# A change to a kernel

A Trainium2 kernel in raw Bass. Each change is traced through the code before it is run; then its result is given, and at the end why.

## The inputs

From the reference program:

~~~python
kernel_name = 'mk_recurrent_d2_jaxref_r8_7c6531'
~~~

The reference program's inputs, by name, type and shape:

~~~text
L0_attn_qkv: float32 [1, 2048, 128]
L0_attn_Wq: float32 [128, 128]
L0_attn_bq: float32 [128]
L0_attn_Wk: float32 [128, 32]
L0_attn_bk: float32 [32]
L0_attn_Wv: float32 [128, 32]
L0_attn_bv: float32 [32]
L0_attn_Wo: float32 [128, 128]
L0_attn_bo: float32 [128]
L0_attn_slopes: float32 [16]
L0_ffn_norm_weight: float32 [128]
L0_ffn_router_weight: float32 [16, 128]
L0_ffn_router_bias: float32 [16]
L0_ffn_fc1_weight: float32 [16, 512, 128]
L0_ffn_fc1_bias: float32 [16, 512]
L0_ffn_fc2_weight: float32 [16, 128, 512]
L0_ffn_fc2_bias: float32 [16, 128]
L1_attn_W_rvk: float32 [384, 128]
L1_attn_W_out: float32 [128, 128]
L1_attn_time_decay: float32 [128]
L1_attn_time_first: float32 [128]
L1_ffn_gate_w: float32 [128, 8]
L1_ffn_gate_b: float32 [8]
L1_ffn_w1: float32 [8, 128, 512]
L1_ffn_b1: float32 [8, 512]
L1_ffn_w2: float32 [8, 512, 128]
L1_ffn_b2: float32 [8, 128]
L1_ffn_ws1: float32 [128, 512]
L1_ffn_bs1: float32 [512]
L1_ffn_ws2: float32 [512, 128]
L1_ffn_bs2: float32 [128]
~~~

## The kernel

This version passes the check below. Parts that the changes do not touch are left out, as marked.

~~~python
import concourse.bass as bass
import numpy as np
from concourse import mybir
from contextlib import ExitStack
F32, BF16, U32 = mybir.dt.float32, mybir.dt.bfloat16, mybir.dt.uint32
ALU, ACT, AX = mybir.AluOpType, mybir.ActivationFunctionType, mybir.AxisListType
T, D, P = 2048, 128, 128
TT = T // P
QC = 512
NCH = T // QC
TPC = QC // P
EPS = 1e-5
H, KVH, DH = 16, 4, 8
G = H // KVH
SCALE = float(DH) ** -0.5
BLK = 32
BIAS_ROWS = 8
KROWS = 3 * BLK
HIDDEN = -1e30
E0, F0 = 16, 512
CAP = T // E0
FT = F0 // P
# ... lines 23 to 28 stand in the diff
TOPK_FROM, TOPK_EVERY, TOKENS_TAKE, QUADS_PER_STEP = 20, 2, 9, 0.9
NEG_BIG = -1e38
# ... lines 31 to 58 left out
        for _ in range(min(n, n_max - done)):
# ... lines 60 to 85 left out
        for at, step in list(late):
# ... lines 87 to 104 left out
MAX_BANKS = (0, 1, 7)
SIDE = ("v", "route", "turn_max", "turn_out", "routeT", "token_of", "fc1", "take", "hidden", "fc2", "y", "wT", "attnT", "s0", "xn1")
def two_layers(nc, x_d, Wq_d, bq_d, Wk_d, bk_d, Wv_d, bv_d, Wo_d, bo_d, slopes_d, nw_d, rw_d, rb_d, fc1_d, fc1b_d,
# ... lines 108 to 114 left out
    with ExitStack() as ctx:
        def sb(name, shape, dt=F32):
            return ctx.enter_context(nc.sbuf_tensor(name, shape, dt))
        def sem(name):
            return ctx.enter_context(nc.semaphore(name))
        def scratch(name, shape, dt=F32):
            return nc.dram_tensor(name, shape, dt, kind="Internal").ap()
        bank = [ctx.enter_context(nc.psum_tensor(f"bank{i}", [P, QC], F32)) for i in range(8)]
        q_parts_d = scratch("q_parts_d", (NCH, 3, D, QC), BF16)
        k_parts_d = scratch("k_parts_d", (NCH, 3, KVH * DH, QC), BF16)
        bias_d = scratch("bias_d", (NCH, 6, 3, H, QC), BF16)
        rows_d = scratch("rows_d", (4, T), BF16)
# ... lines 127 to 137 stand in the diff
        routeT = sb("routeT", [P, TT * ACCW])
# ... lines 139 to 156 left out
        hid_bias = sb("hid_bias", [P, E0 * FT + E1 * FT + FT])
        ident = sb("ident", [P, P])
# ... lines 159 to 162 left out
        zeros = sb("zeros", [P, ACCW])
# ... lines 164 to 172 left out
        probs = sb("probs", [P, TT, E0])
# ... lines 174 to 183 stand in the diff
        in_segment = sb("in_segment", [CAP, E0], U32)
        token_f = sb("token_f", [CAP, E0])
        token_of = sb("token_of", [CAP, E0], U32)
        part_max = sb("part_max", [P, 3, G, TPC, NCH])
        neg_max = sb("neg_max", [P, 2, G * TPC])
        max_part = sb("max_part", [G * TPC, 2, 3, P], BF16)
# ... lines 190 to 197 stand in the diff
        gb_rows = sb("gb_rows", [P, E1])
        decay = sb("decay", [D, 1])
# ... lines 200 to 206 stand in the diff
            v = arena[:, lo:lo + n]
            return v if len(shape) == 1 else v.rearrange("p (a b) -> p a b", a=shape[0])
        q_f, q_rest = part(0, 2, QC), part(1024, 2, QC)
        q_part = part(2048, 1536).bitcast(BF16).rearrange("p (i a t) -> p i a t", i=2, a=3)
        KD = KVH * DH
        k_f, k_rest = part(3584, 2, QC)[0:KD], part(4608, 2, QC)[0:KD]
        k_part = part(5632, 1536)[0:KD].bitcast(BF16).rearrange("p (i a t) -> p i a t", i=2, a=3)
# ... lines 214 to 220 stand in the diff
        fc1_raw, fc2_raw = part(6144, 2, F0), part(7168, 2, F0)
        fc1T, fc2T = part(8192, F0), part(9216, F0)
        wrvk_raw, wout_raw = part(6144, 3, P), part(6528, P)
# ... lines 224 to 229 left out
        lay1 = q_stack[:, :, :, :].rearrange("p c h t -> p (c h t)").bitcast(F32)
        lay1k = k_stack[:, :, :].rearrange("p h t -> p (h t)").bitcast(F32)
        w1 = lay1[:, 0:4096].rearrange("p (e f) -> p e f", e=E1)
        w2 = lay1[:, 4096:8192].rearrange("p (e f) -> p e f", e=E1 * FT)
        ws1 = lay1[:, 8192:8704]
        ws2 = lay1[:, 8704:9216].rearrange("p (e f) -> p e f", e=FT)
# ... lines 236 to 241 stand in the diff
        v_T = part(4096, T)
# ... lines 243 to 250 stand in the diff
        slope_rest = sb("slope_rest", [H, 2])
# ... lines 252 to 255 left out
        hi_b = routeT[0:H, 384:432].bitcast(BF16).rearrange("p (n a b) -> p n a b", n=2, a=3)
        lo_b = routeT[0:H, 512:896].bitcast(BF16).rearrange("p (n a b) -> p n a b", n=2, a=3)
        by_segment = routeT[0:NCH * E0, 0:QC]
# ... lines 259 to 264 stand in the diff
        weights_in = sem("weights_in")
# ... lines 266 to 323 left out
        sums_in = sem("sums_in")
# ... lines 325 to 330 stand in the diff
        rvk_ready = sem("rvk_ready")
        gate_ps = sem("gate_ps")
        gate_diff_ready = sem("gate_diff_ready")
        gate_exp_ready = sem("gate_exp_ready")
# ... lines 335 to 342 stand in the diff
        y1_read = sem("y1_read")
        decay_ready = sem("decay_ready")
        w_ready = sem("w_ready")
        exps_wanted = sem("exps_wanted")
        exps_ready = sem("exps_ready")
        rwkv_ready = sem("rwkv_ready")
        s1_ps = sem("s1_ps")
        silu1_ready = sem("silu1_ready")
        x2_ready = sem("x2_ready")
        x2_out = sem("x2_out")
        dve_step = sem("dve_step")
# ... lines 354 to 361 stand in the diff
            def load_x(i):
# ... lines 363 to 391 left out
            for dst, src in loads:
                sp.dma_start(dst, src).then_inc(weights_in, 16)
            for c in range(NCH):
# ... lines 395 to 416 left out
                sp.wait_ge(bias_out[c], 32)
# ... lines 418 to 423 stand in the diff
                sp.dma_start(fc1_raw[:, e % 2, :].rearrange("p (a d) -> p a d", a=FT),
# ... lines 425 to 430 left out
            for kind, n in order:
# ... lines 432 to 453 left out
                elif kind == "f0":
                    sp.wait_ge(scattered, 16 * E0)
# ... lines 456 to 467 stand in the diff
                sp.dma_start(out_v[:, TPC * i:TPC * (i + 1), :], x[:, TPC * i:TPC * (i + 1), :]).then_inc(x2_out, 16)
            sp.wait_ge(x2_out, 16 * NCH)
        @block.gpsimd
        def _(pool):
            steps = [0]
            def link(ins):
                steps[0] += 1
                ins.then_inc(pool_step, 1)
                pool.wait_ge(pool_step, steps[0])
# ... lines 477 to 479 left out
            def positions(out, step, mult):
                return pool.iota(out, pattern=[[step, out.shape[1]]], base=0, channel_multiplier=mult,
                                 allow_small_or_imprecise_dtypes=True)
            link(pool.memset(ident[:, :], 0.0))
            pool.affine_select(out=ident[:, :], in_=ident[:, :], compare_op=ALU.not_equal, fill=1.0, base=0,
                               pattern=[[-1, P]], channel_multiplier=1).then_inc(ident_ready, 1)
            positions(i_hi, P, 0)
            positions(i_lo, 1, 0).then_inc(positions_ready, 1)
            pool.memset(minus_half[:, :], -0.5)
            for n in range(NCH):
# ... lines 490 to 498 left out
                elif n == 1:
# ... lines 500 to 505 left out
                    pool.tensor_copy(ident_b[:, :], ident[:, :]).then_inc(consts_ready, 1)
                elif n == 2:
                    pool.wait_ge(const_rows_out, 16)
                    for a in range(3):
# ... lines 510 to 512 left out
                        pool.dma_start(k_stack[r + 2:r + 8, :, :],
                                       rows_d[2:3, :].unsqueeze(1).broadcast_to([6, KVH, T])).then_inc(const_in, 16)
# ... lines 515 to 524 left out
            pool.memset(combine[:, :, :], 1.0)
            positions(iota8[:, :], 1, 0)
# ... lines 527 to 532 stand in the diff
            pool.wait_ge(xn_ready, TT)
            pool.wait_ge(rrms_ready, 1)
            link(pool.tensor_tensor(x_route, xn[:, :, :], nw_rows[:, :].unsqueeze(1).broadcast_to([P, TT, D]),
# ... lines 536 to 545 left out
            for kind, n in order:
                if kind == "token_of":
                    pool.wait_ge(side_read, side_at["token_of", 0])
                    for e in range(E0):
                        pool.indirect_dma_start(
                            in_segment[:, e:e + 1], None, cand_at_d,
                            bass.IndirectOffsetOnAxis(ap=row_of[:, e:e + 1], axis=0)).then_inc(in_segment_in, 16)
# ... lines 553 to 556 left out
                elif kind == "gather":
                    if n >= BATCH:
                        pool.wait_ge(side_read, side_at["y", n - BATCH])
                    pool.indirect_dma_start(
                        taken[:, n % BATCH, :], None, table_d,
                        bass.IndirectOffsetOnAxis(ap=token_of[:, n:n + 1], axis=0)).then_inc(taken_in[n % BATCH], 16)
                elif kind == "scatter":
# ... lines 564 to 566 left out
                    pool.indirect_dma_start(
                        sums_d, bass.IndirectOffsetOnAxis(ap=token_of[:, n:n + 1], axis=0), weighted[:, n % 2, :], None,
                        compute_op=ALU.add).then_inc(scattered, 16)
                elif kind == "s0":
# ... lines 571 to 576 stand in the diff
            def link(ins):
                steps[0] += 1
                ins.then_inc(act_step, 1)
                act.wait_ge(act_step, steps[0])
            def bias_hi(c):
                if c >= 2:
                    act.wait_ge(bias_out[c - 2], 32)
                for n in range(2):
                    last = act.activation(
                        hi_w[:, c % 2, n].rearrange("h a (i t) -> h a i t", i=TPC),
                        hi_b[:, n, :, TPC * c:TPC * (c + 1)].unsqueeze(3).broadcast_to([H, 3, TPC, P]), ACT.Copy)
                last.then_inc(hi_ready, 1)
            for c in range(NCH):
                act.wait_ge(turned_ps, c + 1)
                act.activation(xnT[:, QC * c:QC * (c + 1)], bank[c % 2][:, :], ACT.Copy).then_inc(xnT_ready, 1)
# ... lines 592 to 597 left out
                last.then_inc(q_f_ready, 1)
# ... lines 599 to 601 left out
                last.then_inc(k_f_ready, 1)
# ... lines 603 to 617 left out
            def evacuate(kind, n, out, in_):
                act.wait_ge(side_ps, side_at[kind, n])
                act.activation(out, in_, ACT.Copy).then_inc(side_read, 1)
            for kind, n in order:
# ... lines 622 to 629 left out
                elif kind == "pv" and n == last_quad[quads[n][0]]:
# ... lines 631 to 634 left out
                    act.activation(out_sb[:, k % 2, :], bank[5][:, :], ACT.Copy).then_inc(out_sb_ready, 1)
                elif kind == "route":
                    act.wait_ge(shifted_ready, 1)
                    act.activation(probs[:, :, :], probs[:, :, :], ACT.Exp).then_inc(exp0_ready, 1)
# ... lines 639 to 646 left out
                elif kind == "gelu":
                    act.wait_ge(side_read, side_at["hidden", BATCH * (n + 1) - 1])
# ... lines 649 to 655 stand in the diff
                elif kind == "attnT":
# ... lines 657 to 659 left out
            for n in range(3):
                for i in range(NCH):
                    act.wait_ge(rvk_ps, NCH * n + i + 1)
                    dst = (k_T, v_T, r_T)[n][:, QC * i:QC * (i + 1)]
# ... lines 664 to 666 left out
            act.activation(w_col[:, :], decay[:, :], ACT.Exp).then_inc(w_ready, 1)
            act.wait_ge(gate_diff_ready, 1)
            act.activation(sm1[:, 1, :], sm1[:, 0, :], ACT.Exp).then_inc(gate_exp_ready, 1)
            for i in range(NCH):
# ... lines 671 to 694 stand in the diff
            def link(ins):
                steps[0] += 1
                ins.then_inc(dve_step, 1)
                dve.wait_ge(dve_step, steps[0])
            def settle(s, n):
                dve.wait_ge(s, n)
            def stats(tiles):
                for t in tiles:
                    last = dve.bn_stats(bn[:, t, :], x[:, t, :])
                link(last)
                for t in tiles:
                    last = dve.bn_aggr(mv[:, t, :], bn[:, t, :])
                last.then_inc(stats_ready, 1)
# ... lines 708 to 897 left out
            link(dve.tensor_tensor(gates1[:, :, :], bank[6][:, 0:TT * E1].rearrange("p (a e) -> p a e", a=TT),
                                   gb_rows[:, :].unsqueeze(1).broadcast_to([P, TT, E1]), ALU.add))
# ... lines 900 to 968 stand in the diff
                dve.tensor_tensor(x[:, ts, :], x[:, ts, :], xn[:, ts, :], ALU.add).then_inc(x2_ready, 1)
        @block.tensor
        def _(pe):
            pe.wait_ge(ident_ready, 1)
            for c in range(NCH):
                if c >= 2:
                    pe.wait_ge(xnT_ready, c - 1)
                for a in range(TPC):
                    t = TPC * c + a
                    pe.wait_ge(xn_ready, t + 1)
                    mm = pe.transpose(bank[c % 2][:, P * a:P * (a + 1)], xn[:, t, :], ident[:, :])
                mm.then_inc(turned_ps, 1)
# ... lines 981 to 986 left out
                pe.matmul(bank[2 + c % 2][:, :], Wqp[:, :], xnT[:, ts], start=True, stop=True).then_inc(q_ps, 1)
                pe.matmul(bank[4 + c % 2][0:KD, :], Wkp[:, :], xnT[:, ts], start=True, stop=True).then_inc(k_ps, 1)
            pe.wait_ge(weights_in, 16 * N_WEIGHTS)
            pe.transpose(bank[6][:, 0:E0], rw[:, :], ident[0:E0, 0:E0]).then_inc(bias_turned, 1)
            nb = hid_bias_in.shape[0]
            pe.transpose(bank[7][:, 0:nb], hid_bias_in[:, :], ident[0:nb, 0:nb]).then_inc(bias_turned, 1)
# ... lines 993 to 1067 left out
            for kind, n in order:
# ... lines 1069 to 1083 left out
                elif kind == "exp":
# ... lines 1085 to 1098 left out
                    mm.then_inc(exp_ps, 1)
                elif kind == "pv":
# ... lines 1101 to 1106 left out
                    for j in range(G):
                        mm = pe.matmul(bank[5][BLK * j:BLK * (j + 1), lo:QC], v_aug[:, kt, g, :],
                                       probsT[:, (G * n + j) % NP, lo:QC], start=(kt == 0),
                                       stop=(kt == TPC * (c + 1) - 1))
                    mm.then_inc(pv_done, 1)
                elif kind in SIDE:
                    side(kind, n)
            pe.wait_ge(side_read, len(side_at))
            for t in range(TT):
# ... lines 1116 to 1122 stand in the diff
                    if u >= 2:
# ... lines 1124 to 1170 stand in the diff
                    mm = pe.matmul(bank[i][:, P * a:P * (a + 1)], tmp[:, P * t:P * (t + 1)], wT[:, 3, :],
                                   start=True, stop=True)
                mm.then_inc(s1_ps, 1)
# ... lines 1174 to 1197 left out
~~~

## The check

Each version is built for the chip and then run in the instruction-level simulator with its race detector on. The run must end, and the outputs must be finite and agree with the reference within bounds. A version can fail by a data race, a semaphore race, a deadlock, NaN or inf, wrong values, a read of memory that it has not written, or a refusal by the build. The simulator fills memory that was never written with NaN and refuses most reads of bytes that still belong to an earlier tile.

## Change 1, to the kernel above

~~~diff
--- before.py
+++ after.py
@@ -23,6 +23,9 @@
 TAB = D + E0
 ACCW = D + 1
 E1, F1 = 8, 512
+NT1 = (2 * T + E1 * (P - 1)) // P
+PER_LOAD = 3
+ROW = D + E1 + 1
 LOWEST = -3.0e38
 BATCH = 4
 ROUNDS = CAP // 8
@@ -127,11 +130,14 @@
         table_d = scratch("table_d", (T, TAB))
         cand_val_d = scratch("cand_val_d", (E0, NCH, CAP))
         cand_at_d = scratch("cand_at_d", (E0 * NCH * CAP, 1), U32)
+        rows1_d = scratch("rows1_d", (NT1 * P, ROW))
+        acc_d = [scratch(f"acc_d{i}", (T + P, D)) for i in range(2)]
         sums_d = scratch("sums_d", (T, ACCW))
         q_stack = sb("q_stack", [P, NCH, H, QC], BF16)
         k_stack = sb("k_stack", [P, KVH, T], BF16)
         x = sb("x", [P, TT, D])
-        xn = sb("xn", [P, TT, D])
+        xrow = sb("xrow", [P, TT, ROW])
+        xn = xrow[:, :, 0:D]
         xnT = sb("xnT", [P, T])
         v_aug = sb("v_aug", [P, TT, KVH, BLK])
         arena = sb("arena", [P, 16384])
@@ -174,10 +180,6 @@
         row_max = sb("row_max", [P, TT])
         row_sum = sb("row_sum", [P, TT])
         top8 = sb("top8", [NCH * E0, 8])
-        top_at = sb("top_at", [E0, CAP], U32)
-        top_at_f = sb("top_at_f", [E0, CAP])
-        past = sb("past", [E0, CAP])
-        segment_f = sb("segment_f", [E0, CAP])
         list_start = sb("list_start", [E0, 1])
         row_of = sb("row_of", [CAP, E0], U32)
         segment_of = sb("segment_of", [CAP, E0])
@@ -190,8 +192,6 @@
         max_rest = sb("max_rest", [G * TPC, 2, P])
         out_rec = sb("out_rec", [P, TPC, G])
         gates1 = sb("gates1", [P, TT, E1])
-        top1 = sb("top1", [P, TT, 8])
-        top1_at = sb("top1_at", [P, TT, 8], U32)
         combine = sb("combine", [P, TT, E1 + 1])
         b2_all = sb("b2_all", [E1 + 1, D])
         gw = sb("gw", [D, E1])
@@ -200,7 +200,20 @@
         w_col = sb("w_col", [D, 1])
         first = sb("first", [D, 1])
         sm1 = sb("sm1", [P, 4, TT])
-        hot = sb("hot", [P, 2, TT, E1])
+        before = sb("before", [P, P])
+        all_ones = sb("all_ones", [P, P])
+        not_first = sb("not_first", [P, E1, TT])
+        multiples = sb("multiples", [P, TT])
+        tiles_of = sb("tiles_of", [P, E1])
+        tiles_to = sb("tiles_to", [P, E1])
+        slot_of = sb("slot_of", [P, 2, TT], U32)
+        tile_number = sb("tile_number", [1, NT1])
+        expert_f = sb("expert_f", [1, NT1])
+        expert_of = sb("expert_of", [1, NT1], mybir.dt.int32)
+        token_number = sb("token_number", [P, TT])
+        unused_row = sb("unused_row", [P, ROW])
+        add_to = sb("add_to", [P, NT1], U32)
+        gate1 = sb("gate1", [P, NT1])
         iota8 = sb("iota8", [P, E1])
         def part(lo, *shape):
             n = int(np.prod(shape))
@@ -214,7 +227,7 @@
         shared = part(7168, 3072)[0:H].bitcast(BF16).rearrange("p (n a t) -> p n a t", n=4, a=3)
         hi_w = part(10240, 3072)[0:H].bitcast(BF16).rearrange("p (i n a t) -> p i n a t", i=2, n=2, a=3)
         x_route = part(14336, TT, D)
-        fc2b = xn[0:1, :, :].rearrange("p a d -> p (a d)")
+        fc2b = xrow[0:1, :, :].rearrange("p a d -> p (a d)")[:, 0:E0 * D]
         NP = 8
         probsT = part(0, NP, QC)
         out_tok = part(4096, TT, D)
@@ -236,6 +249,15 @@
         PP = lay1[:, 9216:9216 + T + 1]
         AA = lay1[:, 11272:11272 + T + 1]
         BB = lay1[:, 13328:13328 + T + 1]
+        n = TT * E1
+        at = [13336 + n * i for i in range(13)]
+        chosen, slot = (lay1[:, a:a + n].rearrange("p (a e) -> p a e", a=TT) for a in at[0:2])
+        tile_sum, sum_to = (lay1[:, a:a + n].rearrange("p (e a) -> p e a", e=E1) for a in at[2:4])
+        weighed = lay1[:, at[4]:at[4] + 2 * n].rearrange("p (n a e) -> p n a e", n=2, a=TT)
+        past_end = lay1[0:1, at[6]:at[6] + NT1 * E1].rearrange("p (j e) -> p j e", e=E1)
+        hot = lay1[:, at[9]:at[9] + 2 * n].rearrange("p (n a e) -> p n a e", n=2, a=TT)
+        top1 = lay1[:, at[11]:at[11] + n].rearrange("p (a e) -> p a e", a=TT)
+        top1_at = lay1[:, at[12]:at[12] + n].bitcast(U32).rearrange("p (a e) -> p a e", a=TT)
         r_T, k_T = lay1k[:, 0:T], lay1k[:, T:2 * T]
         NHS = 8
         hid1 = part(0, NHS, QC)
@@ -243,8 +265,15 @@
         keep_w, add_w = part(6144, T), part(8192, T)
         old_w, new_w = part(10240, T), part(12288, T)
         tmp = part(14336, T)
-        combineT = tmp[0:E1 + 1, :]
         tmp2 = routeT[:, 0:T]
+        combineT = tmp2[0:E1 + 1, :]
+        RG = 3
+        rows1 = lay1[:, 15384:15384 + 2 * PER_LOAD * ROW].rearrange("p (i w) -> p i w", w=ROW)
+        w1_now = xnT[:, 0:RG * F1].rearrange("p (i f) -> p i f", i=RG)
+        tileT = xnT[:, RG * F1:RG * (F1 + P)].rearrange("p (i f) -> p i f", i=RG)
+        hid_t = part(0, RG, F1)
+        y_t = part(RG * F1, 4, D)
+        acc_in = [part(6144, T), part(8192, T)]
         moe = v_aug[:, :, :, :].rearrange("p a b c -> p (a b c)")
         moe_t = moe.rearrange("p (a b) -> p a b", a=TT)
         wT = sb("wT", [P, 4, P])
@@ -259,6 +288,8 @@
         cand_val = routeT[0:NCH * E0, QC:QC + CAP]
         cand_at = routeT[0:NCH * E0, QC + CAP:QC + 2 * CAP].bitcast(U32)
         routes = routeT[0:E0, 768:768 + NCH * CAP]
+        top_at_f, past, segment_f, top_at = (routeT[0:E0, 1280 + CAP * i:1280 + CAP * (i + 1)] for i in range(4))
+        top_at = top_at.bitcast(U32)
         const_rows = routeT[0:TT, 1024:1280].bitcast(BF16).rearrange("p (n b) -> p n b", n=4)
         x_in = [sem(f"x_in{i}") for i in range(NCH)]
         wqk_in = sem("wqk_in")
@@ -325,6 +356,7 @@
         f0_ready = sem("f0_ready")
         silu0_ready = sem("silu0_ready")
         x1_ready = sem("x1_ready")
+        shared_in = sem("shared_in")
         lay1_in = sem("lay1_in")
         wT_in = sem("wT_in")
         rvk_ps = sem("rvk_ps")
@@ -335,8 +367,28 @@
         combine_ready = sem("combine_ready")
         combine_turned = sem("combine_turned")
         combineT_ready = sem("combineT_ready")
-        moe_bias_ps = sem("moe_bias_ps")
-        moe_bias_read = sem("moe_bias_read")
+        prefix_ps = sem("prefix_ps")
+        consts1_ready = sem("consts1_ready")
+        unused_ready = sem("unused_ready")
+        slots_ready = sem("slots_ready")
+        chosen_ready = sem("chosen_ready")
+        experts_known = sem("experts_known")
+        rows1_clear = sem("rows1_clear")
+        acc_clear = sem("acc_clear")
+        dispatched = sem("dispatched")
+        rows1_in = [sem(f"rows1_in{i}") for i in range(2)]
+        w1_now_ready = sem("w1_now_ready")
+        tile_turned = sem("tile_turned")
+        tileT_ready = sem("tileT_ready")
+        gate1_ready = sem("gate1_ready")
+        hid_t_ps = sem("hid_t_ps")
+        hid_t_biased = sem("hid_t_biased")
+        hid_t_ready = sem("hid_t_ready")
+        y_t_ps = sem("y_t_ps")
+        y_t_ready = sem("y_t_ready")
+        added = [sem(f"added{i}") for i in range(2)]
+        acc_in_ready = sem("acc_in_ready")
+        moe_ready = sem("moe_ready")
         hid1_ps = sem("hid1_ps")
         hid1_ready = sem("hid1_ready")
         y1_ps = sem("y1_ps")
@@ -354,8 +406,10 @@
         pool_step = sem("pool_step")
         act_step = sem("act_step")
         block = ctx.enter_context(nc.Block())
-        units1 = [(e, c) for e in range(E1 + 1) for c in range(NCH)]
         N_WEIGHTS = 17
+        MIX_PER_TILE = 2
+        expert_bias = hid_bias[:, E0 * FT:(E0 + E1) * FT].rearrange("p (e a) -> p e a", e=E1)
+        HB, YB = (0, 1, 4), (2, 3, 5)
         @block.sync
         def _(sp):
             x_v = x_d[0].rearrange("(a p) d -> p a d", p=P)
@@ -418,6 +472,12 @@
                 for a in range(3):
                     sp.dma_start(q_stack[BLK * a:BLK * a + 6, c, :, :].rearrange("n h t -> n (h t)"),
                                  bias_d[c, :, a].rearrange("n h t -> n (h t)")).then_inc(stack_in[c], 16)
+            sp.wait_ge(unused_ready, 1)
+            sp.dma_start(rows1_d.rearrange("(j p) w -> p j w", p=P),
+                         unused_row[:, :].unsqueeze(1).broadcast_to([P, NT1, ROW])).then_inc(rows1_clear, 16)
+            for i in range(2):
+                sp.dma_start(acc_d[i].rearrange("(a p) d -> p a d", p=P),
+                             zeros[:, 0:D].unsqueeze(1).broadcast_to([P, TT + 1, D])).then_inc(acc_clear, 16)
             sp.wait_ge(x_route_ready, 1)
             sp.dma_start(fc2b, fc2b_d.rearrange("(o e) d -> o (e d)", o=1)).then_inc(fc2b_in, 16)
             def load_fc1(e):
@@ -456,12 +516,24 @@
                     sp.dma_start(routeT[:, :].rearrange("p (a w) -> p a w", a=TT),
                                  sums_d.rearrange("(a p) w -> p a w", p=P)).then_inc(sums_in, 16)
             sp.wait_ge(pv_done, len(quads))
-            lay1_loads = [
-                (ws1, ws1_d), (w1, w1_d.rearrange("e d f -> d e f")),
-                (ws2, ws2_d.rearrange("(a p) d -> p a d", p=P)), (w2, w2_d.rearrange("e (a p) d -> p (e a) d", p=P)),
-            ]
-            for dst, src in lay1_loads:
-                sp.dma_start(dst, src).then_inc(lay1_in, 16)
+            sp.dma_start(ws1, ws1_d).then_inc(shared_in, 16)
+            sp.dma_start(ws2, ws2_d.rearrange("(a p) d -> p a d", p=P)).then_inc(shared_in, 16)
+            sp.dma_start(w1, w1_d.rearrange("e d f -> d e f")).then_inc(lay1_in, 16)
+            sp.dma_start(w2, w2_d.rearrange("e (a p) d -> p (e a) d", p=P)).then_inc(lay1_in, 16)
+            sp.wait_ge(dispatched, 16 * 2 * TT)
+            for i in range(NT1 // PER_LOAD):
+                if i >= 2:
+                    sp.wait_ge(gate1_ready, PER_LOAD * (i - 1))
+                    sp.wait_ge(tile_turned, PER_LOAD * (i - 1))
+                sp.dma_start(rows1[:, PER_LOAD * (i % 2):PER_LOAD * (i % 2 + 1), :],
+                             rows1_d[P * PER_LOAD * i:P * PER_LOAD * (i + 1), :].rearrange("(j p) w -> p j w", p=P)
+                             ).then_inc(rows1_in[i % 2], 16)
+            sp.wait_ge(rwkv_ready, 1)
+            for i in range(2):
+                sp.wait_ge(added[i], 16 * len(range(i, NT1, 2)))
+            for i in range(2):
+                sp.dma_start(acc_in[i].rearrange("p (a d) -> p a d", a=TT),
+                             acc_d[i][0:T].rearrange("(a p) d -> p a d", p=P)).then_inc(acc_in_ready, 16)
             out_v = out_d[0].rearrange("(a p) d -> p a d", p=P)
             for i in range(NCH):
                 sp.wait_ge(x2_ready, i + 1)
@@ -527,6 +599,17 @@
             pool.iota(list_start[:, :], pattern=[[0, 1]], base=0, channel_multiplier=NCH * CAP,
                       allow_small_or_imprecise_dtypes=True).then_inc(list_start_ready, 1)
             link(pool.memset(zeros[:, :], 0.0))
+            link(pool.memset(unused_row[:, :], 0.0))
+            pool.iota(unused_row[:, ROW - 1:ROW], pattern=[[0, 1]], base=T, channel_multiplier=1,
+                      allow_small_or_imprecise_dtypes=True).then_inc(unused_ready, 1)
+            positions(token_number[:, :], P, 1)
+            positions(multiples[:, :], P, 0)
+            positions(tile_number[:, :], 1, 0)
+            link(pool.memset(all_ones[:, :], 1.0))
+            link(pool.memset(not_first[:, :, :], 1.0))
+            pool.memset(not_first[:, :, 0:1], 0.0)
+            pool.affine_select(out=before[:, :], in_=all_ones[:, :], compare_op=ALU.is_gt, fill=0.0, base=0,
+                               pattern=[[1, P]], channel_multiplier=-1).then_inc(consts1_ready, 1)
             pool.dma_start(sums_d.rearrange("(a p) w -> p a w", p=P),
                            zeros[:, :].unsqueeze(1).broadcast_to([P, TT, ACCW])).then_inc(sums_zero, 16)
             pool.wait_ge(weights_in, 16 * N_WEIGHTS)
@@ -571,6 +654,21 @@
                     ts = slice(TPC * n, TPC * (n + 1))
                     pool.wait_ge(stats_ready, 2 * NCH - n)
                     inverse_root(rstd[:, ts], mv[:, ts, 1], ts).then_inc(rstd_ready, 1)
+            pool.wait_ge(slots_ready, 1)
+            pool.wait_ge(rows1_clear, 16)
+            for n in range(2):
+                for t in range(TT):
+                    pool.indirect_dma_start(
+                        rows1_d, bass.IndirectOffsetOnAxis(ap=slot_of[:, n, t:t + 1], axis=0), xrow[:, t, :], None
+                    ).then_inc(dispatched, 16)
+            pool.wait_ge(acc_clear, 32)
+            for j in range(NT1):
+                pool.wait_ge(y_t_ready, j + 1)
+                if j >= 2:
+                    pool.wait_ge(added[j % 2], 16 * (j // 2))
+                pool.indirect_dma_start(
+                    acc_d[j % 2], bass.IndirectOffsetOnAxis(ap=add_to[:, j:j + 1], axis=0), y_t[:, j % 4, :], None,
+                    compute_op=ALU.add).then_inc(added[j % 2], 16)
         @block.scalar
         def _(act):
             steps = [0]
@@ -649,7 +747,7 @@
                     act.activation(hidden0, hidden0, ACT.Gelu).then_inc(gelu0_ready, 1)
                 elif kind == "silu0":
                     act.wait_ge(f0_ready, 1)
-                    act.activation(routeT[:, 0:T], xn[:, :, :].rearrange("p a d -> p (a d)"), ACT.Silu
+                    act.activation(routeT[:, 0:T].rearrange("p (a d) -> p a d", a=TT), xn[:, :, :], ACT.Silu
                                    ).then_inc(silu0_ready, 1)
                 elif kind == "wT":
                     evacuate(kind, n, wT[:, :, :].rearrange("p a d -> p (a d)"), bank[6][:, :])
@@ -671,24 +769,58 @@
                 act.wait_ge(combine_turned, i + 1)
                 act.activation(combineT[:, QC * i:QC * (i + 1)], bank[i][0:E1 + 1, :], ACT.Copy
                                ).then_inc(combineT_ready, 1)
-            exps_at = 8
-            for n, (e, c) in enumerate(units1):
-                if n == exps_at:
-                    act.wait_ge(exps_wanted, 1)
-                    act.activation(old_w, old_w, ACT.Exp)
-                    act.activation(new_w, new_w, ACT.Exp)
-                    act.activation(keep_w, keep_w, ACT.Exp)
-                    act.activation(add_w, add_w, ACT.Exp).then_inc(exps_ready, 1)
+            for c in range(NCH):
                 for a in range(FT):
-                    u = n * FT + a
+                    u = c * FT + a
                     act.wait_ge(hid1_ps, u + 1)
-                    if n >= 2:
-                        act.wait_ge(y1_ps, n - 1)
-                    b = E0 * FT + e * FT + a
+                    if c >= 2:
+                        act.wait_ge(y1_ps, c - 1)
+                    b = E0 * FT + E1 * FT + a
                     act.activation(hid1[:, u % NHS, :], bank[u % 4][:, :], ACT.Gelu, bias=hid_bias[:, b:b + 1]
                                    ).then_inc(hid1_ready, 1)
-            act.wait_ge(y1_read, len(units1))
-            act.activation(moe, moe, ACT.Silu).then_inc(silu1_ready, 1)
+            act.wait_ge(exps_wanted, 1)
+            act.activation(old_w, old_w, ACT.Exp)
+            act.activation(new_w, new_w, ACT.Exp)
+            act.activation(keep_w, keep_w, ACT.Exp)
+            act.activation(add_w, add_w, ACT.Exp).then_inc(exps_ready, 1)
+            act.wait_ge(lay1_in, 32)
+            act.wait_ge(y1_ps, NCH)
+            def take_w1(j):
+                e = act.value_load(expert_of[0:1, j:j + 1], min_val=0, max_val=E1 - 1)
+                if j >= RG:
+                    act.wait_ge(hid_t_ps, j - RG + 1)
+                act.activation(w1_now[:, j % RG, :], w1[:, bass.ds(e, 1), :].rearrange("p o f -> p (o f)"), ACT.Copy
+                               ).then_inc(w1_now_ready, 1)
+            def take_tile(j):
+                act.wait_ge(tile_turned, j + 1)
+                if j >= RG:
+                    act.wait_ge(hid_t_ps, j - RG + 1)
+                act.activation(tileT[:, j % RG, :], bank[6][:, P * (j % 4):P * (j % 4 + 1)], ACT.Copy
+                               ).then_inc(tileT_ready, 1)
+            def give(j):
+                act.wait_ge(gate1_ready, j + 1)
+                act.wait_ge(y_t_ps, j + 1)
+                if j >= 4:
+                    act.wait_ge(added[j % 2], 16 * (j // 2 - 1))
+                act.activation(y_t[:, j % 4, :], bank[YB[j % 3]][:, 0:D], ACT.Copy, scale=gate1[:, j:j + 1]
+                               ).then_inc(y_t_ready, 1)
+            take_w1(0)
+            take_w1(1)
+            take_tile(0)
+            for j in range(NT1):
+                if j + 2 < NT1:
+                    take_w1(j + 2)
+                if j + 1 < NT1:
+                    take_tile(j + 1)
+                act.wait_ge(hid_t_biased, j + 1)
+                act.activation(hid_t[:, j % RG, :], hid_t[:, j % RG, :], ACT.Gelu).then_inc(hid_t_ready, 1)
+                if j:
+                    give(j - 1)
+            give(NT1 - 1)
+            for i in range(NCH):
+                act.wait_ge(moe_ready, i + 1)
+                act.activation(moe[:, QC * i:QC * (i + 1)], moe[:, QC * i:QC * (i + 1)], ACT.Silu
+                               ).then_inc(silu1_ready, 1)
         @block.vector
         def _(dve):
             steps = [0]
@@ -900,69 +1032,143 @@
             for t in range(TT):
                 last = dve.max(top1[:, t, :], gates1[:, t, :])
             link(last)
+            dve.tensor_tensor(sm1[:, 0, :], top1[:, :, 1], top1[:, :, 0], ALU.subtract).then_inc(gate_diff_ready, 1)
             for t in range(TT):
-                dve.max_index(top1_at[:, t, :], top1[:, t, :], gates1[:, t, :])
-            dve.tensor_tensor(sm1[:, 0, :], top1[:, :, 1], top1[:, :, 0], ALU.subtract).then_inc(gate_diff_ready, 1)
-            settle(gate_diff_ready, 1)
+                last = dve.max_index(top1_at[:, t, :], top1[:, t, :], gates1[:, t, :])
+            link(last)
             for n in range(2):
                 link(dve.tensor_copy(row_max[:, :], top1_at[:, :, n]))
                 link(dve.tensor_tensor(hot[:, n, :, :], iota8[:, :].unsqueeze(1).broadcast_to([P, TT, E1]),
                                        over_tiles(row_max[:, :], E1), ALU.is_equal))
+            dve.tensor_tensor(chosen[:, :, :], hot[:, 0, :, :], hot[:, 1, :, :], ALU.add).then_inc(chosen_ready, 1)
             dve.wait_ge(gate_exp_ready, 1)
             link(dve.tensor_scalar(sm1[:, 2, :], sm1[:, 1, :], 1.0, None, ALU.add))
             link(dve.reciprocal(sm1[:, 2, :], sm1[:, 2, :]))
             link(dve.tensor_tensor(sm1[:, 3, :], sm1[:, 1, :], sm1[:, 2, :], ALU.mult))
-            link(dve.tensor_tensor(hot[:, 0, :, :], hot[:, 0, :, :], over_tiles(sm1[:, 2, :], E1), ALU.mult))
-            link(dve.tensor_tensor(hot[:, 1, :, :], hot[:, 1, :, :], over_tiles(sm1[:, 3, :], E1), ALU.mult))
-            dve.tensor_tensor(combine[:, :, 0:E1], hot[:, 0, :, :], hot[:, 1, :, :], ALU.add).then_inc(combine_ready, 1)
+            dve.tensor_tensor(weighed[:, 0, :, :], hot[:, 0, :, :], over_tiles(sm1[:, 2, :], E1), ALU.mult)
+            link(dve.tensor_tensor(weighed[:, 1, :, :], hot[:, 1, :, :], over_tiles(sm1[:, 3, :], E1), ALU.mult))
+            dve.tensor_tensor(combine[:, :, 0:E1], weighed[:, 0, :, :], weighed[:, 1, :, :], ALU.add
+                              ).then_inc(combine_ready, 1)
             settle(combine_ready, 1)
-            for i in range(NCH):
-                dve.wait_ge(moe_bias_ps, i + 1)
-                dve.tensor_copy(moe[:, QC * i:QC * (i + 1)], bank[4 + i % 2][:, :]).then_inc(moe_bias_read, 1)
-            settle(moe_bias_read, NCH)
+            dve.wait_ge(consts1_ready, 1)
+            dve.tensor_copy(xrow[:, :, D:D + E1], combine[:, :, 0:E1])
+            dve.tensor_copy(xrow[:, :, ROW - 1], token_number[:, :])
+            over_slots = lambda v: v.unsqueeze(2).broadcast_to([P, E1, TT])
+            dve.wait_ge(prefix_ps, 1)
+            link(dve.tensor_copy(tile_sum[:, :, :], bank[7][:, P:2 * P].rearrange("p (a e) -> p e a", a=TT)))
+            link(dve.tensor_tensor_scan(sum_to[:, :, :].rearrange("p e a -> p (e a)"),
+                                        not_first[:, :, :].rearrange("p e a -> p (e a)"),
+                                        tile_sum[:, :, :].rearrange("p e a -> p (e a)"), 0.0, ALU.mult, ALU.add))
+            link(dve.tensor_tensor(weighed[:, 0].rearrange("p a e -> p (a e)").rearrange("p (e a) -> p e a", a=TT),
+                                   over_slots(sum_to[:, :, TT - 1]), multiples[:, :].unsqueeze(1).broadcast_to([P, E1, TT]),
+                                   ALU.is_gt))
+            link(dve.tensor_reduce(tiles_of[:, :],
+                                   weighed[:, 0].rearrange("p a e -> p (a e)").rearrange("p (e a) -> p e a", a=TT),
+                                   AX.X, ALU.add))
+            link(dve.tensor_tensor_scan(tiles_to[:, :], all_ones[:, 0:E1], tiles_of[:, :], 0.0, ALU.mult, ALU.add))
+            link(dve.tensor_tensor(tiles_of[:, :], tiles_to[:, :], tiles_of[:, :], ALU.subtract))
+            link(dve.tensor_tensor(sum_to[:, :, :], sum_to[:, :, :], tile_sum[:, :, :], ALU.subtract))
+            link(dve.scalar_tensor_tensor(sum_to[:, :, :], over_slots(tiles_of[:, :]), float(P), sum_to[:, :, :],
+                                          ALU.mult, ALU.add))
+            link(dve.tensor_tensor(slot[:, :, :], bank[7][:, 0:P].rearrange("p (a e) -> p a e", a=TT),
+                                   sum_to[:, :, :].rearrange("p e a -> p a e"), ALU.add))
+            link(dve.tensor_tensor(weighed[:, :, :, :], hot[:, :, :, :],
+                                   slot[:, :, :].unsqueeze(1).broadcast_to([P, 2, TT, E1]), ALU.mult))
+            link(dve.tensor_reduce(sm1[:, 0:2, :], weighed[:, :, :, :], AX.X, ALU.add))
+            dve.tensor_copy(slot_of[:, :, :], sm1[:, 0:2, :]).then_inc(slots_ready, 1)
+            link(dve.tensor_tensor(past_end[:, :, :], tile_number[:, :].unsqueeze(2).broadcast_to([1, NT1, E1]),
+                                   tiles_to[0:1, :].unsqueeze(1).broadcast_to([1, NT1, E1]), ALU.is_ge))
+            link(dve.tensor_reduce(expert_f[:, :], past_end[:, :, :], AX.X, ALU.add))
+            link(dve.tensor_scalar(expert_f[:, :], expert_f[:, :], float(E1 - 1), None, ALU.min))
+            dve.tensor_copy(expert_of[:, :], expert_f[:, :]).then_inc(experts_known, 1)
             def wkv():
                 dve.wait_ge(w_ready, 1)
                 dve.wait_ge(rvk_ready, 3 * NCH)
                 yield link(dve.tensor_scalar(w_col[:, :], w_col[:, :], -1.0, None, ALU.mult))
-                yield link(dve.tensor_tensor_scan(PP[:, 1:T + 1], w_col[:, :].broadcast_to([P, T]), k_T, NEG_BIG,
-                                                  ALU.add, ALU.max))
-                yield link(dve.scalar_tensor_tensor(tmp, k_T, first[:, :], PP[:, 0:T], ALU.add, ALU.max))
-                yield link(dve.tensor_tensor(old_w, PP[:, 0:T], tmp, ALU.subtract))
-                yield link(dve.scalar_tensor_tensor(new_w, k_T, first[:, :], tmp, ALU.add, ALU.subtract))
-                yield link(dve.scalar_tensor_tensor(keep_w, PP[:, 0:T], w_col[:, :], PP[:, 1:T + 1], ALU.add,
-                                                    ALU.subtract))
-                yield dve.tensor_tensor(add_w, k_T, PP[:, 1:T + 1], ALU.subtract).then_inc(exps_wanted, 1)
-                yield dve.wait_ge(exps_ready, 1)
-                yield link(dve.tensor_tensor(tmp, add_w, v_T, ALU.mult))
-                yield link(dve.tensor_tensor_scan(AA[:, 1:T + 1], keep_w, tmp, 0.0, ALU.mult, ALU.add))
-                yield link(dve.tensor_tensor_scan(BB[:, 1:T + 1], keep_w, add_w, 0.0, ALU.mult, ALU.add))
-                yield link(dve.tensor_tensor(tmp, old_w, AA[:, 0:T], ALU.mult))
-                yield link(dve.tensor_tensor(keep_w, new_w, v_T, ALU.mult))
-                yield link(dve.tensor_tensor(tmp, tmp, keep_w, ALU.add))
-                yield link(dve.tensor_tensor(tmp2, old_w, BB[:, 0:T], ALU.mult))
-                yield link(dve.tensor_tensor(tmp2, tmp2, new_w, ALU.add))
-                for i in range(NCH):
-                    yield link(dve.reciprocal(tmp2[:, QC * i:QC * (i + 1)], tmp2[:, QC * i:QC * (i + 1)]))
-                yield link(dve.tensor_tensor(tmp, tmp, tmp2, ALU.mult))
-                yield dve.tensor_tensor(tmp, tmp, r_T, ALU.mult).then_inc(rwkv_ready, 1)
+                pieces = [slice(QC * i, QC * (i + 1)) for i in range(NCH)]
+                after = lambda v, c: v[:, c.start + 1:c.stop + 1]
+                for c in pieces:
+                    yield link(dve.tensor_tensor_scan(after(PP, c), w_col[:, :].broadcast_to([P, QC]), k_T[:, c],
+                                                      PP[:, c.start:c.start + 1], ALU.add, ALU.max))
+                for c in pieces:
+                    yield link(dve.scalar_tensor_tensor(tmp[:, c], k_T[:, c], first[:, :], PP[:, c], ALU.add, ALU.max))
+                for c in pieces:
+                    yield link(dve.tensor_tensor(old_w[:, c], PP[:, c], tmp[:, c], ALU.subtract))
+                for c in pieces:
+                    yield link(dve.scalar_tensor_tensor(new_w[:, c], k_T[:, c], first[:, :], tmp[:, c], ALU.add,
+                                                        ALU.subtract))
+                for c in pieces:
+                    yield link(dve.scalar_tensor_tensor(keep_w[:, c], PP[:, c], w_col[:, :], after(PP, c), ALU.add,
+                                                        ALU.subtract))
+                for c in pieces:
+                    last = dve.tensor_tensor(add_w[:, c], k_T[:, c], after(PP, c), ALU.subtract)
+                    if c is pieces[-1]:
+                        yield last.then_inc(exps_wanted, 1)
+                    else:
+                        yield last
+                yield "exps"
+                dve.wait_ge(exps_ready, 1)
+                for c in pieces:
+                    yield link(dve.tensor_tensor(tmp[:, c], add_w[:, c], v_T[:, c], ALU.mult))
+                for sums, in_ in ((AA, tmp), (BB, add_w)):
+                    for c in pieces:
+                        yield link(dve.tensor_tensor_scan(after(sums, c), keep_w[:, c], in_[:, c],
+                                                          sums[:, c.start:c.start + 1], ALU.mult, ALU.add))
+                for c in pieces:
+                    yield link(dve.tensor_tensor(tmp2[:, c], old_w[:, c], BB[:, c], ALU.mult))
+                for c in pieces:
+                    yield link(dve.tensor_tensor(tmp2[:, c], tmp2[:, c], new_w[:, c], ALU.add))
+                for c in pieces:
+                    for h in (c.start, c.start + QC // 2):
+                        v = tmp2[:, h:h + QC // 2]
+                        yield link(dve.reciprocal(v, v))
+                for c in pieces:
+                    yield link(dve.tensor_tensor(tmp[:, c], old_w[:, c], AA[:, c], ALU.mult))
+                for c in pieces:
+                    yield link(dve.tensor_tensor(keep_w[:, c], new_w[:, c], v_T[:, c], ALU.mult))
+                for c in pieces:
+                    yield link(dve.tensor_tensor(tmp[:, c], tmp[:, c], keep_w[:, c], ALU.add))
+                for c in pieces:
+                    yield link(dve.tensor_tensor(tmp[:, c], tmp[:, c], tmp2[:, c], ALU.mult))
+                for c in pieces:
+                    last = dve.tensor_tensor(tmp[:, c], tmp[:, c], r_T[:, c], ALU.mult)
+                    yield last.then_inc(rwkv_ready, 1) if c is pieces[-1] else last
             mixing = wkv()
-            for n, (e, c) in enumerate(units1):
-                if n not in (7, 8, 9):
+            for c in range(NCH):
+                for _ in range(7):
+                    if next(mixing, None) == "exps":
+                        break
+                dve.wait_ge(y1_ps, c + 1)
+                dve.tensor_copy(moe[:, QC * c:QC * (c + 1)], bank[4 + c % 2][:, :]).then_inc(y1_read, 1)
+            settle(y1_read, NCH)
+            dve.wait_ge(experts_known, 1)
+            for j in range(NT1):
+                e = dve.value_load(expert_of[0:1, j:j + 1], min_val=0, max_val=E1 - 1)
+                i = j // PER_LOAD
+                dve.wait_ge(rows1_in[i % 2], 16 * (i // 2 + 1))
+                r = rows1[:, PER_LOAD * (i % 2) + j % PER_LOAD, :]
+                dve.tensor_copy(add_to[:, j:j + 1], r[:, ROW - 1:ROW])
+                dve.tensor_copy(gate1[:, j:j + 1], r[:, D:D + E1][:, bass.ds(e, 1)]).then_inc(gate1_ready, 1)
+                dve.wait_ge(hid_t_ps, j + 1)
+                if j >= RG:
+                    dve.wait_ge(y_t_ps, j - RG + 1)
+                dve.tensor_tensor(hid_t[:, j % RG, :].rearrange("p (a t) -> p a t", a=FT),
+                                  bank[HB[j % 3]][:, :].rearrange("p (a t) -> p a t", a=FT),
+                                  expert_bias[:, bass.ds(e, 1), :].rearrange("p o a -> p (o a)").unsqueeze(2)
+                                  .broadcast_to([P, FT, P]), ALU.add).then_inc(hid_t_biased, 1)
+                for _ in range(MIX_PER_TILE):
                     next(mixing, None)
-                dve.wait_ge(y1_ps, n + 1)
-                y = bank[4 + n % 2]
-                for a in range(TPC):
-                    t = TPC * c + a
-                    s = combine[:, t, e:e + 1]
-                    last = dve.scalar_tensor_tensor(moe_t[:, t, :], y[:, P * a:P * (a + 1)], s, moe_t[:, t, :],
-                                                    ALU.mult, ALU.add)
-                last.then_inc(y1_read, 1)
-                settle(y1_read, n + 1)
             for _ in mixing:
                 pass
-            dve.wait_ge(silu1_ready, 1)
+            settle(rwkv_ready, 1)
+            dve.wait_ge(acc_in_ready, 32)
+            for i in range(NCH):
+                c = slice(QC * i, QC * (i + 1))
+                link(dve.tensor_tensor(moe[:, c], moe[:, c], acc_in[0][:, c], ALU.add))
+                dve.tensor_tensor(moe[:, c], moe[:, c], acc_in[1][:, c], ALU.add).then_inc(moe_ready, 1)
             for i in range(NCH):
                 ts = slice(TPC * i, TPC * (i + 1))
+                dve.wait_ge(silu1_ready, i + 1)
                 dve.wait_ge(s1_ps, i + 1)
                 link(dve.tensor_tensor(xn[:, ts, :], bank[i][:, :].rearrange("p (a d) -> p a d", a=TPC),
                                        moe_t[:, ts, :], ALU.mult))
@@ -1116,7 +1322,6 @@
                 mm = pe.matmul(bank[6][:, E1 * t:E1 * (t + 1)], xnT[:, P * t:P * (t + 1)], gw[:, :],
                                start=True, stop=True)
             mm.then_inc(gate_ps, 1)
-            pe.wait_ge(lay1_in, 16 * 4)
             for n in range(3):
                 for i in range(NCH):
                     u = NCH * n + i
@@ -1124,47 +1329,81 @@
                         pe.wait_ge(rvk_ready, u - 1)
                     pe.matmul(bank[4 + i % 2][:, :], wT[:, (2, 1, 0)[n], :], xnT[:, QC * i:QC * (i + 1)],
                               start=True, stop=True).then_inc(rvk_ps, 1)
+            pe.wait_ge(consts1_ready, 1)
+            pe.wait_ge(chosen_ready, 1)
+            picks = chosen[:, :, :].rearrange("p a e -> p (a e)")
+            pe.matmul(bank[7][:, 0:P], before[:, :], picks, start=True, stop=True)
+            pe.matmul(bank[7][:, P:2 * P], all_ones[:, :], picks, start=True, stop=True).then_inc(prefix_ps, 1)
             pe.wait_ge(combine_ready, 1)
             for i in range(NCH):
                 for a in range(TPC):
                     t = TPC * i + a
                     mm = pe.transpose(bank[i][0:E1 + 1, P * a:P * (a + 1)], combine[:, t, :], ident[:, :])
                 mm.then_inc(combine_turned, 1)
+            pe.wait_ge(shared_in, 32)
             pe.wait_ge(rvk_ready, 3 * NCH)
-            for i in range(NCH):
-                pe.wait_ge(combineT_ready, i + 1)
-                if i >= 2:
-                    pe.wait_ge(moe_bias_read, i - 1)
-                for a in range(TPC):
-                    t = TPC * i + a
-                    mm = pe.matmul(bank[4 + i % 2][:, P * a:P * (a + 1)], combineT[:, P * t:P * (t + 1)], b2_all[:, :],
-                                   start=True, stop=True)
-                mm.then_inc(moe_bias_ps, 1)
-            pe.wait_ge(moe_bias_read, NCH)
-            def second(n):
-                e, c = units1[n]
-                w = w2[:, FT * e:FT * (e + 1), :] if e < E1 else ws2
-                pe.wait_ge(hid1_ready, FT * (n + 1))
-                if n >= 2:
-                    pe.wait_ge(y1_read, n - 1)
+            pe.wait_ge(combineT_ready, NCH)
+            def second(c):
+                pe.wait_ge(hid1_ready, FT * (c + 1))
+                if c >= 2:
+                    pe.wait_ge(y1_read, c - 1)
                 for t in range(TPC):
+                    out = bank[4 + c % 2][:, P * t:P * (t + 1)]
                     for a in range(FT):
-                        mm = pe.matmul(bank[4 + n % 2][:, P * t:P * (t + 1)],
-                                       hid1[:, (n * FT + a) % NHS, P * t:P * (t + 1)], w[:, a, :],
-                                       start=(a == 0), stop=(a == FT - 1))
+                        pe.matmul(out, hid1[:, (c * FT + a) % NHS, P * t:P * (t + 1)], ws2[:, a, :],
+                                  start=(a == 0), stop=False)
+                    mm = pe.matmul(out, combineT[:, P * (TPC * c + t):P * (TPC * c + t + 1)], b2_all[:, :],
+                                   start=False, stop=True)
                 mm.then_inc(y1_ps, 1)
-            for n, (e, c) in enumerate(units1):
-                w = w1[:, e, :] if e < E1 else ws1
+            for c in range(NCH):
                 for a in range(FT):
-                    u = n * FT + a
+                    u = c * FT + a
                     if u >= 4:
                         pe.wait_ge(hid1_ready, u - 3)
-                    pe.matmul(bank[u % 4][:, :], w[:, P * a:P * (a + 1)], xnT[:, QC * c:QC * (c + 1)],
+                    pe.matmul(bank[u % 4][:, :], ws1[:, P * a:P * (a + 1)], xnT[:, QC * c:QC * (c + 1)],
                               start=True, stop=True).then_inc(hid1_ps, 1)
-                if n:
-                    second(n - 1)
-            second(len(units1) - 1)
+                if c:
+                    second(c - 1)
+            second(NCH - 1)
+            pe.wait_ge(y1_read, NCH)
+            pe.wait_ge(slots_ready, 1)
+            pe.wait_ge(experts_known, 1)
+            pe.wait_ge(lay1_in, 32)
+            def turn_tile(j):
+                i = j // PER_LOAD
+                pe.wait_ge(rows1_in[i % 2], 16 * (i // 2 + 1))
+                if j >= 4:
+                    pe.wait_ge(tileT_ready, j - 3)
+                pe.transpose(bank[6][:, P * (j % 4):P * (j % 4 + 1)],
+                             rows1[:, PER_LOAD * (i % 2) + j % PER_LOAD, 0:D], ident[:, :]).then_inc(tile_turned, 1)
+            def products(j):
+                e = pe.value_load(expert_of[0:1, j:j + 1], min_val=0, max_val=E1 - 1)
+                pe.wait_ge(hid_t_ready, j + 1)
+                if j >= 3:
+                    pe.wait_ge(y_t_ready, j - 2)
+                w = w2.rearrange("p (e a) d -> p e a d", a=FT)
+                for a in range(FT):
+                    mm = pe.matmul(bank[YB[j % 3]][:, 0:D], hid_t[:, j % RG, P * a:P * (a + 1)],
+                                   w[:, bass.ds(e, 1), a, :].rearrange("p o d -> p (o d)"),
+                                   start=(a == 0), stop=(a == FT - 1))
+                mm.then_inc(y_t_ps, 1)
+            turn_tile(0)
+            for j in range(NT1):
+                if j + 1 < NT1:
+                    turn_tile(j + 1)
+                pe.wait_ge(w1_now_ready, j + 1)
+                pe.wait_ge(tileT_ready, j + 1)
+                if j >= 3:
+                    pe.wait_ge(hid_t_biased, j - 2)
+                for a in range(FT):
+                    mm = pe.matmul(bank[HB[j % 3]][:, P * a:P * (a + 1)], w1_now[:, j % RG, P * a:P * (a + 1)],
+                                   tileT[:, j % RG, :], start=True, stop=True)
+                mm.then_inc(hid_t_ps, 1)
+                if j:
+                    products(j - 1)
+            products(NT1 - 1)
             pe.wait_ge(rwkv_ready, 1)
+            pe.wait_ge(y_t_ready, NT1)
             for i in range(NCH):
                 for a in range(TPC):
                     t = TPC * i + a
~~~

### Trace

1. Hunks in order.
- Constants: `NT1` = (4096+1016)//128 = 39, `PER_LOAD` 3, `ROW` 137.
- DRAM `rows1_d` [4992,137], `acc_d` two of [2176,128]; `xn` becomes a view of `xrow` [128,16,137].
- `top_at*`, `past`, `segment_f` move into `routeT[0:16, 1280:1792]`; `top1`, `top1_at`, `hot` move into `lay1`; routing tensors are added.
- `fc2b` views `xrow`; `combineT` moves from `tmp` to `tmp2`; `rows1` in `lay1`; `w1_now`, `tileT` in `xnT`; `hid_t`, `y_t`, `acc_in` in `arena`.
- New semaphores; `HB` = (0,1,4), `YB` = (2,3,5).
- SP: clears, split weight loads, `rows1` loads, `acc_in` loads.
- Pool: constants, dispatch scatter, accumulating scatter.
- ACT: shared expert, `take_w1`, `take_tile`, `give`.
- DVE: slot arithmetic, `wkv` in pieces, tile loop.
- PE: prefix matmuls into bank 7, `turn_tile`, `products`.

2. Layout in `lay1`, 16384 words per partition. `n` = 128, so `at` runs 13336 to 14872 and `top1_at` ends at 15000. `past_end` needs 312 words from 14104, ending at 14416, below `at[9]` = 14488. `rows1` takes 15384 + 822 = 16206, inside. `BB` covers 13328 to 15376, so the whole `at` region lies in `BB[:, 8:]`. Does the `BB` scan overwrite live data? It comes in the tile loop, on DVE, after the linked slot arithmetic. PE's read of `chosen` is closed by `dve.wait_ge(prefix_ps, 1)`. `BB[:, 0]` at 13328 is untouched.

3. Space. `xrow` adds 576 bytes, `before` and `all_ones` 1024, `not_first` 512, `unused_row` 548. Four tensors of 512 bytes, `top1`, `top1_at` and `hot` (2048) leave. The net change is small and the total cannot be formed.

4. `top_at_f` and neighbours at 1280 to 1792 start where `routes` (768 to 1280) and `const_rows` (1024 to 1280) end. Their readers against the `sums_d` load over `routeT` are in lines left out.

5. Initial values of the scans. The new scans read `PP[:, 0:1]`, `AA[:, 0:1]`, `BB[:, 0:1]`. The old code read column 0 through `PP[:, 0:T]`, `AA[:, 0:T]`, `BB[:, 0:T]`, so a writer exists; its lines are left out. Piece c reads the last column of piece c-1 behind `link`.

6. `combineT` in `tmp2`. ACT writes it after `combine_turned`; PE reads it in `second`. DVE first writes `tmp2` after 12 yields past the exps, within the tile loop, after `dve.wait_ge(y1_ps, c + 1)` for c = 3. That increment sits on the last `combineT` matmul, which closes it.

7. `wkv` pacing. Yields before `"exps"`: 1 + 6·4 = 25, then `"exps"` is the 26th. Trips c = 0..2 take 21; c = 3 takes yields 22 to 26 and breaks. `exps_wanted` is raised before the tile loop. The wait on `exps_ready` comes at j = 0 after `hid_t_biased`; ACT runs the exps before `take_w1(0)`, so no cycle forms. ACT's Gelu at c = 2 needs `y1_ps` ≥ 1, `second(2)` needs `y1_read` ≥ 1, both met by then.

8. `rows1` ring. Load i = 2 waits `gate1_ready` ≥ 3 and `tile_turned` ≥ 3, covering tiles 0..2 in slot 0. PE's `turn_tile(6)` is issued at j = 5 and needs DVE past tile 2; it is. Load 12 waits for 33, tiles up to 32, the contents of load 10. Each slot has its own semaphore. The `add_to` copy precedes the incrementing copy on DVE, and Pool reads `add_to` behind `y_t_ready`, which follows `gate1_ready`.

9. `expert_of`. DVE writes it in `dve.tensor_copy(expert_of[:, :], expert_f[:, :]).then_inc(experts_known, 1)`. DVE and PE both wait on `experts_known`. ACT has no such wait: before `take_w1(0)` stand only `exps_wanted`, `lay1_in` and `y1_ps`. Is the `value_load` ordered otherwise? `exps_wanted` is raised by the last `add_w` instruction, about 25 DVE instructions later with `link` waits between them. The Trainium skill, "PSUM — Partial Sum Buffer", gives VectorE's queue as strict FIFO, and each `link` waits for completion of a later instruction. The write is therefore covered transitively by `act.wait_ge(exps_wanted, 1)`.

10. `w1_now` and `tileT` overwrite `xnT`. The last PE readers are the shared matmuls at c = 3, issued before `second(3)`; `act.wait_ge(y1_ps, NCH)` covers them, matmuls completing in order. `hid_t` (0..1536) and `y_t` (1536..2048) overlay `hid1`; their writers follow `y1_ps` = 4 likewise. Slot reuse waits `hid_t_ps` ≥ j-2 and `y_t_ps` ≥ j-2, matching RG = 3.

11. Bank 6 in the tile loop. `turn_tile(j)` writes columns `P*(j%4)` of bank 6; `take_tile(j)` reads them on ACT. By hand: PE issues `turn_tile(0)`, then at j = 0 at once `turn_tile(1)`, whose only waits are `rows1_in[0]` ≥ 16, already met, and none on `tileT_ready` since j < 4. ACT's `take_tile(0)` waits only `tile_turned` ≥ 1, raised when transpose 0 completes. So ACT reads bank 6 columns 0..127, all 128 partitions, while PE writes columns 128..255 of the same bank. Nothing orders them: `pe.wait_ge(tileT_ready, j + 1)` stands after `turn_tile(j + 1)`. Middle trip: `turn_tile(11)` waits `tileT_ready` ≥ 8, and the j = 9 trip waited for 10 (tile 9); `take_tile(10)` remains unordered against it. Last: `turn_tile(38)` against `take_tile(37)`, the same. The Trainium skill, "PSUM — Partial Sum Buffer", states that two engines on one bank and quadrant collide even at disjoint columns, and that guards go by bank. This is a PSUM bank conflict, unordered on every trip.

12. Other banks. HB reuse waits `hid_t_biased` ≥ j-2, YB reuse `y_t_ready` ≥ j-2. Banks 4 and 5 are freed by `pe.wait_ge(y1_read, NCH)`. The two prefix matmuls into bank 7 do not accumulate and complete before `prefix_ps`. Final writes to banks 0..3 wait `y_t_ready` = 39.

13. DMAs. The 32 dispatch scatters into `rows1_d` fly together on distinct slots, after `rows1_clear`; SP waits the full 512. `added[j%2]` has one DMA in flight each; `give(4)` waits `added[0]` ≥ 16, freeing `y_t` slot 0. Indices in a tile are unique: padding rows carry T+p. Totals are 320 and 304. The late write to `xn` follows `acc_in_ready`, after dispatch. `acc_in` overwrites `keep_w` and `add_w` after `rwkv_ready`.

14. Legality. Register-indexed operands appear as a PE moving operand and as ACT and DVE reads; the Trainium skill does not say that these are refused. The DVE instructions take one PSUM input each.

15. Weighing. A build refusal of a register-indexed operand is possible but not shown by any printed line. The certain fault is step 11: PE's transpose into bank 6 and ACT's copy out of it have no order from the first trip. The forecast is a data race on PSUM bank 6.

Verdict before the run: it fails with a data race (chance of passing: 25 in 100).

### Result

The version failed with a data race.

~~~text
PsumBankConflict: PSUM bank conflict (core 0): Activation READ(bank6) and the earlier PE WRITE(bank6) both use PSUM bank 6, partitions 0-31, and nothing orders them: the earlier instruction is PE instruction #3060 and engine Activation is only synchronized with PE instructions through #3059.
Prior Instruction I-12502 :  PE Matmult wait:S[rows1_in0]>=16 out=[dt.float32@bank6_set+128:[[512, 128], [1, 128]]] in=[dt.float32@ident_set:[[128, 128], [1, 128]], dt.float32@q_stack_set+15521:[[16384, 128], [1, 128]]] start_tensor_calc=True stop_tensor_calc=True is_transpose=True tile_size=(128, 128) tile_position=(0, 0)  update:S[tile_turned]++1
Current Instruction I-3206 : ACT Activation wait:S[tile_turned]>=1 out=[dt.float32@xnT_set+1536:[[2048, 128], [1, 128]]] in=[dt.float32@bank6_set:[[512, 128], [1, 128]], 0, 1, 0] func=ActivationFunctionType.Copy  update:S[tileT_ready]++1
~~~

## Trying a fix

Step 11 found this: PE instruction #3060 is `turn_tile(1)` writing bank 6 at offset 128, and I-3206 is `take_tile(0)` reading offset 0, ordered only through #3059. Consecutive tiles need separate banks; bank 7 is free after `slots_ready`, so alternation keeps the lookahead.

~~~diff
--- before.py
+++ after.py
@@ -796,5 +796,5 @@
                 if j >= RG:
                     act.wait_ge(hid_t_ps, j - RG + 1)
-                act.activation(tileT[:, j % RG, :], bank[6][:, P * (j % 4):P * (j % 4 + 1)], ACT.Copy
+                act.activation(tileT[:, j % RG, :], bank[6 + j % 2][:, 0:P], ACT.Copy
                                ).then_inc(tileT_ready, 1)
             def give(j):
@@ -1373,7 +1373,7 @@
                 i = j // PER_LOAD
                 pe.wait_ge(rows1_in[i % 2], 16 * (i // 2 + 1))
-                if j >= 4:
-                    pe.wait_ge(tileT_ready, j - 3)
-                pe.transpose(bank[6][:, P * (j % 4):P * (j % 4 + 1)],
+                if j >= 2:
+                    pe.wait_ge(tileT_ready, j - 1)
+                pe.transpose(bank[6 + j % 2][:, 0:P],
                              rows1[:, PER_LOAD * (i % 2) + j % PER_LOAD, 0:D], ident[:, :]).then_inc(tile_turned, 1)
             def products(j):
~~~

`turn_tile(j)` now shares a bank only with tile j-2, whose copy is counted by `tileT_ready` >= j-1. PE waits for `slots_ready`, which follows the last DVE read of bank 7. The wait adds no cycle: trip j-1 already needed `tileT_ready` >= j before `turn_tile(j + 1)`. The risk left is a second fault in the tile loop or the final sums that the early stop hid, such as wrong values or a register-indexed access. Chance of passing: 78 in 100.

The patched version passed the check.

The pass confirms that alternating banks 6 and 7 clears the reported conflict (not run on a chip). The patch cures the fault. Transposing one tile ahead is kept. "Consecutive tiles need separate banks" is false: waiting for `tileT_ready` ≥ j before `turn_tile(j)` would also order them, and would still transpose one tile ahead of its products, but that transpose could no longer overlap the copy of tile j-1. "shares a bank only with tile j-2" is false too: every earlier tile of its parity shares it, covered by the same count.

## Why change 1 failed

The rule comes from the Trainium skill, "PSUM — Partial Sum Buffer": two engines may not use one bank and quadrant at once, even at disjoint columns. A chip would be harmed where the two overlap in time: the page reports `PSUM_COLLISION` and wrong data for colliding reads. Before the change, the expert loop gave each unit a whole bank, `bank[u % 4]` or `bank[4 + n % 2]`, and waited for its reader before reuse.

The trace in hindsight. Step 11 decided it and named the reported pair, `turn_tile(1)` against `take_tile(0)`. Its words "unordered on every trip" are false: trip j = 38 issues no transpose, so 38 pairs are unordered over 39 trips. Step 14's "take one PSUM input each" is false: the count is at most one, and the scans read none.

Steps 4 and 5 rested on left-out lines, and step 3 formed no space total. The run reached the simulator, so the build accepted the space and the register-indexed operands doubted in steps 14 and 15. The patched version keeps ACT's `value_load` of `expert_of` without an `experts_known` wait, so the checker accepts the ordering of step 9.

To carry over. When a change builds a ring of PSUM slots between two engines, map each slot to its bank and check that each access by one engine is ordered against every access by the other, whatever the slot, wherever the two share a bank and quadrant. A wait that only guards reuse of the same columns does not order them.
